# A change to a kernel

A Trainium2 kernel in Tile. Each change is traced through the code before it is run; then its result is given, and at the end why.

## The inputs

From the reference program:

~~~python
kernel_name = 'mk_cond_resid_d1_seqx_r2_855ae6'
def setup_inputs(seed: int=0):
    np.random.seed(seed)
    _w = jnp.asarray
    def _rec_inputs():
        import jax
        import jax.numpy as jnp
        _rk = jax.random.key(seed)
        x = -0.000125 + 0.9999 * jax.random.normal(jax.random.fold_in(_rk, 1), (8, 512, 1024), jnp.float32)
        _lenS = 512 - jax.random.randint(jax.random.fold_in(_rk, 7), (8,), 0, max(1, 512 // 4) + 1, jnp.int32)
        _lenS2 = 512 - jax.random.randint(jax.random.fold_in(_rk, 8), (8,), 0, max(1, 512 // 4) + 1, jnp.int32)
        cond_2048 = 7.82532e-05 + 0.0100527 * jax.random.normal(jax.random.fold_in(_rk, 11), (8, 1024), jnp.float32)
        return (x, cond_2048)
    x, cond_2048 = _rec_inputs()
    def _L0_cond_setup():
        import jax, jax.numpy as jnp
        import numpy as np
        NUM_BLOCKS = 8
        NUM_LAYERS = 4
        EPS = 1e-06
        key = jax.random.key(seed)
        ks = jax.random.split(key, 6)
        B, S, H = (4, 2048, 1024)
        inputs = jax.random.normal(ks[0], (B, S, H), dtype=jnp.float32)
        query_vectors = jax.random.normal(ks[1], (NUM_LAYERS, H), dtype=jnp.float32) * 0.01
        lim = float(np.sqrt(6.0 / (H + H)))
        Wk = jax.random.uniform(ks[2], (H, H), minval=-lim, maxval=lim, dtype=jnp.float32)
        Wo = jax.random.uniform(ks[3], (H, H), minval=-lim, maxval=lim, dtype=jnp.float32)
        rms_weight = jnp.ones((H,), dtype=jnp.float32)
        ln_gamma = jnp.ones((H,), dtype=jnp.float32)
        ln_beta = jnp.zeros((H,), dtype=jnp.float32)
        return {'inputs': inputs, 'layer_idx': 1, 'rms_weight': rms_weight, 'query_vectors': query_vectors, 'Wk': Wk, 'Wo': Wo, 'ln_gamma': ln_gamma, 'ln_beta': ln_beta}
    _L0_cond_all = _L0_cond_setup()
    _L0_cond_in = {k: v for k, v in _L0_cond_all.items() if k in ('rms_weight', 'Wk', 'Wo', 'ln_gamma', 'ln_beta')}
    del _L0_cond_all
    return {'x': x, 'cond_2048': cond_2048, 'L0_cond_rms_weight': _L0_cond_in['rms_weight'], 'L0_cond_Wk': _L0_cond_in['Wk'], 'L0_cond_Wo': _L0_cond_in['Wo'], 'L0_cond_ln_gamma': _L0_cond_in['ln_gamma'], 'L0_cond_ln_beta': _L0_cond_in['ln_beta']}
~~~

## The kernel

This version passes the check below. Parts that the changes do not touch are left out, as marked.

~~~python
from contextlib import ExitStack
import concourse.bass as bass
import concourse.tile as tile
from concourse import mybir
from concourse._compat import with_exitstack
F32 = mybir.dt.float32
BF16 = mybir.dt.bfloat16
AF = mybir.ActivationFunctionType
ALU = mybir.AluOpType
AX = mybir.AxisListType
P = 128
EPS = 1e-6
BIG = 1e30
LAYER = 1
NBLK = 8
GROUPS=(2,2,2,2)
SLOTS = {"x": 14, "A": 2, "big": 3, "s": 2, "lt": 2, "pr": 1, "tab": 2, "blkT": 1,
         "bss": 1, "sm": 1, "sk": 1, "sum": 8, }
KINDS = "AAAAAAAA" + "A" * 24
UNITS=[[(1,"P"),(1,"P"),(2,"P")],[(2,"P"),(2,"P")],[(2,"P"),(2,"P")],[(2,"P"),(1,"P"),(1,"P")]]
LAT = 0.15
EARLY = 0.3
ATT = (1000, 44, 60, 76)
PITCH = 2.45
class Buf:
    def __init__(self, fam, shape, dtype, name, turn=None):
        self.fam, self.shape, self.dtype, self.name, self.turn = fam, shape, dtype, name, turn
        self.users, self.slot, self.t = [], None, None
class Step:
    def __init__(self, name, eng, dur, fn, after, bufs, early, tail):
        self.name, self.eng, self.dur, self.fn = name, eng, dur, fn
        self.after, self.bufs, self.early, self.tail = list(after), list(bufs), early, tail
        self.next, self.due, self.start, self.end, self.fix, self.cap = [], 1e9, None, None, None, 1e9
class Plan:
    def __init__(self, slots):
        self.steps, self.slots = [], dict(slots)
    def add(self, name, eng, dur, fn, after=(), bufs=(), early=0.0, tail=0.0):
        s = Step(name, eng, dur, fn, [a for a in after if a is not None], bufs, early, tail)
        for a in s.after:
            a.next.append(s)
        for b in s.bufs:
            b.users.append(s)
        self.steps.append(s)
        return s
    def order(self):
# ... lines 46 to 48 left out
        rank = {s: min(s.due - s.dur, s.cap) if s.fix is None else s.fix for s in self.steps}
        waiting = {s: len(s.after) for s in self.steps}
        free = {e: 0.0 for e in ("PE", "ACT", "DVE", "POOL", "SP")}
        room = {f: list(range(n)) for f, n in self.slots.items()}
        left = {}
        ready = [s for s in self.steps if not waiting[s]]
        at = {s: 0.0 for s in ready}
        running, done, now = [], [], 0.0
# ... lines 57 to 60 left out
        def fits(s):
            need = {}
            for b in s.bufs:
                if b.slot is None:
                    need[b.fam] = need.get(b.fam, 0) + 1
                    if b.turn is not None and b.turn > min(turns[b.fam]):
                        return False
            return all(len(room[f]) >= n for f, n in need.items())
        while len(done) < len(self.steps):
# ... lines 70 to 76 left out
            while moved:
                moved = False
                for e in free:
# ... lines 80 to 101 left out
                    for n in s.next:
                        waiting[n] -= 1
                        lag = 0.05 if n.eng == e and e != "SP" else LAT + s.tail
                        at[n] = max(at.get(n, 0.0), s.end + lag)
                        if not waiting[n]:
                            ready.append(n)
            later = [t for t in free.values() if t > now + 1e-9] + [at[s] for s in ready if at[s] > now + 1e-9]
# ... lines 109 to 126 left out
):
    nc = tc.nc
    B, S, H = x.shape
    HC = H // P
    QU = H // 4
    HF = QU // 2
    RT = 2
    VEC = 2
    assert sum(GROUPS) == B
    const = ctx.enter_context(tc.tile_pool(name="const", bufs=1))
    flow = ctx.enter_context(tc.tile_pool(name="flow", bufs=1))
    ps = ctx.enter_context(tc.tile_pool(name="ps", bufs=1, space=bass.MemoryType.PSUM))
    ctx.enter_context(tc.manual_schedule())
    plan = Plan(SLOTS)
    def flat(t):
        return t.rearrange("p a b -> p (a b)")
    def buf(fam, shape, name, dtype=F32, turn=None):
        return Buf(fam, shape, dtype, name, turn)
    def T(b):
        if b.t is None:
            pool = ps if b.fam in ("big", "s") else flow
            b.t = pool.tile(b.shape, b.dtype, tag=f"{b.fam}_{b.slot}", name=b.name)
        return b.t
    def fixed(shape, name, dtype=F32):
        return const.tile(shape, dtype, tag=name, name=name)
    xf = x.rearrange("b s h -> (b s) h")
    of = out.rearrange("b s h -> (b s) h")
    groups, at = [], 0
    for n, g in enumerate(GROUPS):
        lo, hi = at * S, (at + g) * S
# ... lines 157 to 162 left out
    sizes = sorted(set(GROUPS))
    GR, BR = 30, 31
    ident = fixed([P, P], "ident")
    diag4 = fixed([P, 32], "diag4")
    gbq = fixed([P, QU], "gbq")
    qw = fixed([P, QU], "qw")
    gam = fixed([P, H], "gam")
    junk = fixed([P, H], "junk", BF16)
    eps_t = fixed([P, 1], "eps_t")
    half_t = fixed([P, 4 * RT], "half_t")
    b_gq = Buf("tab", [P, QU], F32, "gamq")
    own = fixed([P, groups[0]["g"]], "own")
    xs = fixed([P, groups[0]["rows"], 2], "xs")
    pst = fixed([P, 2], "pst")
    bnt = fixed([P, 2, 6], "bnt")
    junkd = fixed([P, H], "junkd", BF16)
    pickgb = fixed([P, 2, P], "pickgb") if 4 in sizes else None
    b_v = Buf("A", [P, 4, QU], F32, "wq")
    b_w = Buf("A", [P, 6, P], F32, "wide")
    wq = lambda i: T(b_v)[:, i, :]
    blk = {g: fixed([P, 32], f"blk{g}") for g in sizes}
    b_s = Buf("A", [P, 4, P], F32, "spread")
    band = {g: fixed([P, P], f"band{g}") for g in sizes}
    pick = {g: fixed([P, 2, P], f"pick{g}") for g in sizes}
    far = {g: fixed([P, 32], f"far{g}") for g in sizes}
    stat = {n: [fixed([P, RT, 2, 32], f"stat{n}_{i}") for i in range(2)] for n in sorted({min(n, 1) * G["g"] for n, G in enumerate(groups)})}
    wkT = fixed([P, HC, H], "wkT")
    woT = fixed([P, HC, H], "woT")
    pool = nc.gpsimd
    def keep(v, pattern, base, mult, op=ALU.is_ge, fill=0.0):
        pool.affine_select(out=v, in_=v, pattern=pattern, compare_op=op, fill=fill, base=base, channel_multiplier=mult)
    def within(v, steps, base, width, fill=0.0):
        keep(v, steps, base, 1, fill=fill)
        keep(v, [[-s, n] for s, n in steps], width - 1 - base, -1, fill=fill)
    def spots(v, pattern, base, fill=1.0):
        keep(v, pattern, base, 1, ALU.not_equal, fill)
    def c_first():
        pool.memset(T(b_v), 0.0)
        pool.memset(gbq, 0.0)
        pool.memset(ident, 0.0)
        spots(ident, [[-1, P]], 0)
    def c_blk(g):
        pool.memset(blk[g], 1.0)
        within(blk[g], [[-16 // g, 32]], 0, 16 // g)
    def c_small():
        pool.memset(eps_t, EPS)
        pool.memset(half_t, -0.5)
        pool.memset(diag4, 0.0)
        for j in range(4):
            spots(diag4, [[-1, 32]], -32 * j)
        pool.memset(T(b_w), 0.0)
        for i, base in ((4, 0), (5, -GR)):
            spots(T(b_w)[:, i, :].rearrange("p (j m) -> p j m", j=4), [[-32, 4], [0, 32]], base)
        spots(T(b_w)[:, 0:4, :], [[-32, 4], [0, P]], -GR)
    def c_far(g):
        pool.memset(far[g], 0.0)
        for j in range(4):
            lo = far[g][32 * j : 32 * j + 32, : NBLK * g].rearrange("p (b n) -> p b n", n=NBLK)
            within(lo, [[-8, g], [0, NBLK]], 0, 8, fill=-BIG)
    def c_spread(g):
        pool.memset(T(b_s), 1.0)
        within(T(b_s).rearrange("p j (m i) -> p j m i", m=g), [[-32, 4], [-8, g], [0, P // g]], 0, 8)
    def c_band(g):
        pool.memset(band[g], 0.0)
        for h in range(2):
            lo = band[g][32 * h : 32 * h + 32].rearrange("p (m i) -> p m i", m=g)
            spots(lo, [[-1, g], [0, P // g]], -VEC)
    def c_pick(g):
        pool.memset(pick[g], 0.0)
        for k in range(2):
            v = pick[g][:, k, :].rearrange("p (r i m) -> p r i m", r=2, i=2)
            u = v[:, :, :, VEC : VEC + g]
            pool.memset(u, 1.0)
            within(u, [[0, 2], [-64, 2], [-8, g]], -32 * k, 8)
            if g == 4:
                pool.memset(pickgb[:, k, :], 0.0)
                v = pickgb[:, k, :].rearrange("p (r i m) -> p r i m", r=2, i=2)
            spots(v[:, :, :, 0:1], [[0, 2], [-64, 2], [0, 1]], -32 * k - GR, fill=-1.0 / H)
            spots(v[:, :, :, 1:2], [[0, 2], [-64, 2], [0, 1]], -32 * k - BR)
    def c_stat(g):
        if not g:
            n = groups[0]["g"]
            pool.memset(own, 1.0)
            within(own, [[-(P // n), n]], 0, P // n)
        for t in stat[g]:
            pool.memset(t, 0.0)
            pool.memset(t[:, :, :, 1:2], 1.0)
            if not g:
                continue
            v = t[:, :, :, VEC : VEC + g]
            pool.memset(v, -1.0)
            within(v, [[0, RT], [0, 2], [-(P // g), g]], 0, P // g)
    first = plan.add("c_first", "POOL", 1.0, c_first, bufs=[b_v])
    c_b = {g: plan.add(f"c_blk{g}", "POOL", 0.5, lambda g=g: c_blk(g)) for g in sizes}
    small = plan.add("c_small", "POOL", 3.0, c_small, bufs=[b_w])
    c_f = {g: plan.add(f"c_far{g}", "POOL", 1.5, lambda g=g: c_far(g)) for g in sizes}
    c_p = {g: plan.add(f"c_pick{g}", "POOL", 1.5, lambda g=g: c_pick(g)) for g in sizes}
    c_sp = {g: plan.add(f"c_spread{g}", "POOL", 2.0, lambda g=g: c_spread(g), bufs=[b_s]) for g in sizes[:1]}
    c_bd = {g: plan.add(f"c_band{g}", "POOL", 0.6, lambda g=g: c_band(g)) for g in sizes}
    c_st = {g: plan.add(f"c_stat{g}", "POOL", 1.2, lambda g=g: c_stat(g)) for g in stat}
    def quarters(v):
        return v.rearrange("(j k) -> j k", j=4)
    def rows(t, k):
        return t.rearrange("(j m) c -> m j c", m=32)[k]
    def load_vectors():
        nc.scalar.dma_start(out=rows(wq(0), 0), in_=quarters(cond[LAYER]))
        nc.scalar.dma_start(out=rows(wq(1), 0), in_=quarters(rms_w))
        nc.scalar.dma_start(out=rows(gbq, GR), in_=quarters(gamma))
        nc.scalar.dma_start(out=rows(gbq, BR), in_=quarters(beta))
        nc.scalar.preload_act_table_set("natural_log_exp_and_others")
    vec = plan.add("vec", "ACT", 3.0, load_vectors, [first], [b_v], tail=2.0)
    rate = 2.45
    stage, xt = {}, {}
    loads = [("w", 0, 0)] + [("x", 0, t) for t in range(groups[0]["rows"] // RT)] + [("w", 0, s) for s in (1, 2, 3)] + [("w", 1, s) for s in range(4)]
    loads += [("x", G["n"], t) for G in groups[1:] for t in range(G["rows"] // RT)]
    prev = None
    for kind, n, t in loads:
        b = buf("x", [P, RT, H], f"{kind}{n}_{t}")
        if kind == "w":
            src = (wk, wo)[n].rearrange("(q r f p) h -> f q p r h", q=2, r=2, f=2, p=P)[t // 2, t % 2]
# ... lines 283 to 295 left out
    def spread_gamma():
        for j in range(4):
            nc.tensor.matmul(T(b_g)[:, j, :], T(b_w)[:, j, :], gbq, start=True, stop=True)
    s = plan.add("pgam", "PE", 2.6, spread_gamma, [vec, small], [b_g, b_w])
    gam_ok = plan.add("gam", "ACT", 1.05, lambda: nc.scalar.copy(gam, flat(T(b_g))), [s], [b_g])
    b_h = buf("s", [P, QU], "pgq")
    s = plan.add("pgq", "PE", 0.7, lambda: nc.tensor.matmul(T(b_h), T(b_w)[:, 5, :], gbq, start=True, stop=True), [vec, small], [b_h, b_w])
    s = plan.add("gamq", "ACT", 0.4, lambda: nc.scalar.copy(T(b_gq), T(b_h)), [s], [b_h, b_gq])
    def gamq_ends():
        for j in range(4):
            keep(T(b_gq)[32 * j : 32 * j + 32, :], [[0, QU]], GR - 1, -1, fill=1.0)
    gamq_ok = plan.add("gamq1", "POOL", 1.6, gamq_ends, [s], [b_gq])
    turned = {}
    def turn(which, s):
        sb, ld = stage[which, s]
        wT = (wkT, woT)[which].rearrange("p c (q f k) -> p c q f k", q=4, f=2)
        parts = []
        for h4 in range(2):
            pt = buf("big", [P, 4, RT * P], f"pt{which}_{s}_{h4}")
            def go(h4=h4, pt=pt):
                for c in range(4):
                    for r in range(RT):
                        nc.tensor.transpose(
                            T(pt)[:, c, r * P : (r + 1) * P], T(sb)[:, r, bass.ts(4 * h4 + c, P)], ident
                        )
            def evac(h4=h4, pt=pt):
                dst = wT[:, 4 * h4 : 4 * h4 + 4, 2 * (s % 2) : 2 * (s % 2) + 2, s // 2, :]
                src = T(pt).rearrange("p c (r k) -> p c r k", r=RT)
                (nc.scalar.copy if h4 == 0 else nc.vector.tensor_copy)(dst, src)
            a = plan.add(f"tr{which}_{s}_{h4}", "PE", 1.04, go, [ld, first], [sb, pt])
            parts.append(plan.add(
                f"ev{which}_{s}_{h4}", ("ACT", "DVE")[h4], (1.0, 1.2)[h4], evac, [a], [pt]
            ))
        turned[which, s] = parts
# ... lines 330 to 334 left out
    def attention(G):
        n, g, early = G["n"], G["g"], 2.0
        NB = NBLK * g
        def add(*a, **k):
            st = plan.add(*a, early=EARLY, **k)
            st.cap = ATT[n]
            return st
        bs = buf("s", [P, QU], f"bs{n}")
        nt = G["rows"] // RT
        last = groups[n - 1]["pc_ok"] if n else None
        for t in range(nt):
            xb, ld = xt[n, t]
            def sums(t=t, xb=xb):
                for r in range(RT):
                    for j in range(4):
                        nc.tensor.matmul(
                            T(bs)[32 * j : 32 * j + 32, :], blk[g], T(xb)[:, r, bass.ts(j, QU)],
                            start=(t == 0 and r == 0), stop=(t == nt - 1 and r == RT - 1),
                        )
            last = add(f"bs{n}_{t}", "PE", 1.0, sums, [ld, c_b[g], last], [bs, xb])
        bss = buf("bss", [P, QU], f"bss{n}")
        a = add(f"bss{n}", "ACT", 0.4, lambda: nc.scalar.copy(T(bss), T(bs)), [last], [bs, bss])
        pblk = buf("s", [P, 2, P], f"pblk{n}")
        def to_columns():
            for c in range(2):
                nc.tensor.transpose(T(pblk)[:, c, :], T(bss)[:, bass.ts(c, P)], ident)
        a = add(f"pblk{n}", "PE", 0.42, to_columns, [a, first], [pblk, bss])
        blkT = buf("blkT", [P, 2, 4, 32], f"blkT{n}")
# ... lines 363 to 365 left out
        )
        def product(dst, wT, qs, lo, hi, cs=(0, HC)):
            for c in range(*cs):
                for j in qs:
                    nc.tensor.matmul(
                        dst[32 * j : 32 * j + 32, lo:hi], T(blkT)[:, c % 2, c // 2, :],
                        wT[:, c, j * QU + lo : j * QU + hi], start=(c == 0), stop=(c == HC - 1),
                    )
        keys = buf("s", [P, QU], f"keys{n}")
        parts = ((0, HF, (0, HC), (0, 1)), (HF, QU, (0, HC), (2, 3)))
        if n:
            parts = [(0, QU, (2 * i, 2 * i + 2), range(4)) for i in range(4)]
        k = None
        for i, (lo, hi, cs, need) in enumerate(parts):
            k = add(
                f"keys{n}_{i}", "PE", 3.8 / len(parts),
                lambda lo=lo, hi=hi, cs=cs: product(T(keys), wkT, range(4), lo, hi, cs),
                [cols, k, *(p for s in need for p in turned[0, s])], [keys, blkT],
            )
        sm = buf("sm", [P, 68], f"sm{n}")
        sk = buf("sk", [P, 2], f"sk{n}")
        ss = lambda: T(sm)[:, 0:1]
        rk = lambda: T(sm)[:, 1 : 1 + NB]
# ... lines 389 to 403 left out
        def over_partitions():
            nc.tensor.matmul(row(0), ss().to_broadcast([P, P]), diag4[:, :NB], start=True, stop=True)
            nc.tensor.matmul(row(1), T(sk)[:, 0:1].to_broadcast([P, P]), diag4[:, :NB], start=True, stop=False)
            nc.tensor.matmul(row(1), ident, far[g][:, :NB], start=False, stop=True)
        pc_ok = add(f"pc{n}", "PE", 0.82, over_partitions, [a1, a2, small, c_f[g]], [pc, sm, sk])
        G["pc_ok"] = pc_ok
        def rms():
            nc.scalar.activation(lv(), row(0), AF.Ln, bias=eps_t, scale=1.0 / H)
            nc.scalar.activation(rk(), lv(), AF.Exp, scale=-0.5)
        a = add(f"rk{n}", "ACT", 0.5, rms, [pc_ok], [pc, sm])
        def scores():
            nc.vector.scalar_tensor_tensor(row(2), row(1), -1.0, rk(), ALU.mult, ALU.mult)
            nc.vector.tensor_reduce(T(sk)[:, 0:1], row(2), AX.X, ALU.min)
# ... lines 417 to 422 left out
        def weights():
            nc.vector.reciprocal(one(17), one(16))
            nc.vector.scalar_tensor_tensor(
                row(1), row(0), one(17), diag4[:, :NB], ALU.mult, ALU.mult, accum_out=wc()
            )
        w_ok = add(f"wt{n}", "DVE", 0.5, weights, [a], [pc, sk])
        V = buf("s", [P, QU], f"V{n}")
        pr = buf("pr", [P, QU], f"pr{n}")
        pb = buf("big", [P, 4, QU], f"pb{n}")
        ptab = buf("s", [P, 2, QU], f"ptab{n}")
        tab = buf("tab", [P, 2 * QU], f"tab{n}")
        G["pb"], G["tab"] = pb, tab
        def scaled(lo, hi):
            if g == 4:
                nc.vector.tensor_scalar(T(pr)[:, lo:hi], T(V)[:, lo:hi], wc(), None, ALU.mult)
            else:
                nc.vector.scalar_tensor_tensor(
                    T(pr)[:, lo:hi], T(V)[:, lo:hi], wc(), gbq[:, lo:hi], ALU.mult, ALU.add
                )
        def spread_out(lo, hi):
            for j in range(4):
                nc.tensor.matmul(T(pb)[:, j, lo:hi], T(b_s)[:, j, :], T(pr)[:, lo:hi], start=True, stop=True)
        def spread_tab():
            for h in range(2):
                r = slice(32 * h, 32 * h + 32)
                nc.tensor.matmul(flat(T(pb)[:, 2 * h : 2 * h + 2, :]), band[g][r, :], T(tab)[r, :], start=True, stop=True)
        v = None
        ends = []
        if n == 0:
            c = None
            for f in range(2):
                v = add(
                    f"V{n}_{f}", "PE", 1.9, lambda f=f: product(T(V), woT, range(4), f * HF, f * HF + HF),
                    [cols, c, pc_ok, *turned[1, 2 * f], *turned[1, 2 * f + 1]], [V, blkT],
                )
                c = add(f"pr{n}_{f}", "DVE", 0.35, lambda f=f: scaled(f * HF, f * HF + HF), [v, w_ok, vec], [V, pr, sk])
                ends.append(add(
                    f"pb{n}_{f}", "PE", 1.16, lambda f=f: spread_out(f * HF, f * HF + HF), [c, c_sp[g]], [pb, pr, b_s]
                ))
        else:
            wo_ok = [p for s in range(4) for p in turned[1, s]]
            for q in range(4):
                v = add(
                    f"V{n}_{q}", "PE", 0.95,
                    lambda q=q: product(T(V), woT, range(4), 0, QU, (2 * q, 2 * q + 2)), [cols, pc_ok, v, *wo_ok], [V, blkT],
                )
            c = add(f"pr{n}", "DVE", 0.45, lambda: scaled(0, QU), [v, w_ok, vec], [V, pr, sk])
        rows_of = pr
        if n == 0:
            rows_of = buf("bss", [P, QU], f"prg{n}")
            c = add(
                f"prg{n}", "POOL", 0.65, lambda: pool.tensor_tensor(T(rows_of), T(pr), T(b_gq), ALU.mult), [c, gamq_ok],
                [rows_of, pr, b_gq],
            )
        def table():
            for k in range(2):
                nc.tensor.matmul(T(ptab)[:, k, :], pick[g][:, k, :], T(rows_of), start=True, stop=g < 4)
                if g == 4:
                    nc.tensor.matmul(T(ptab)[:, k, :], pickgb[:, k, :], gbq, start=False, stop=True)
        a = add(f"ptab{n}", "PE", 1.05 if g < 4 else 2.0, table, [c, c_p[g]], [ptab, rows_of])
        G["tab_ok"] = add(f"tab{n}", "ACT", 0.6, lambda: nc.scalar.copy(T(tab), flat(T(ptab))), [a], [ptab, tab])
        if n:
            ends = [add(f"pb{n}", "PE", 0.9, spread_tab, [G["tab_ok"], c_bd[g]], [pb, tab])]
        G["pb_ok"] = ends
        if n == 0:
            def spread_stats():
                for h in range(2):
                    nc.vector.bn_stats(out=bnt[:, h, :], in_=flat(T(pb)[:, 2 * h : 2 * h + 2, :]))
                nc.vector.bn_aggr(out=pst, in_=bnt)
                nc.vector.tensor_scalar(pst[:, 1:2], pst[:, 1:2], EPS, None, ALU.add)
            G["pst_ok"] = add("pst", "DVE", 1.7, spread_stats, ends, [pb])
    used = {g: 0 for g in stat}
    last_use = {}
    def unit(G, tiles, how):
        n, g = G["n"], G["g"]
        add = plan.add
        NU = RT * len(tiles)
        k0 = G["first"] + RT * tiles[0]
        sums = buf("sum", [P, 4, NU], f"sum{k0}")
        at = lambda i: (xt[n, tiles[i // RT]][0], i % RT)
        X = lambda i: T(at(i)[0])[:, at(i)[1], :]
        sq, ys = [], []
        if n == 0:
            dotted(G, tiles, how, sums, X)
            return
        for i in range(NU):
            xb, ld = xt[n, tiles[i // RT]]
            y = add(
                f"y{k0 + i}", "DVE", 1.15,
                lambda i=i: nc.vector.scalar_tensor_tensor(
                    X(i), X(i), 1.0, flat(T(G["pb"])), ALU.mult, ALU.add, accum_out=T(sums)[:, 0, i : i + 1]
                ), [ld, *G["pb_ok"]], [xb, sums, G["pb"]],
            )
            ys.append(y)
            sq.append(add(
                f"sq{k0 + i}", "ACT", 1.27,
                lambda i=i: nc.scalar.activation(
                    junk, X(i), AF.Square, bias=T(sums)[:, 0, i : i + 1], scale=-float(H),
                    accum_out=T(sums)[:, 1, i : i + 1],
                ), [y], [xb, sums],
            ))
        def std():
            v = T(sums)
            if how == "P":
                pool.tensor_scalar(v[:, 2, :], v[:, 1, :], 1.0 / H**3, EPS, ALU.mult, ALU.add)
                pool.tensor_tensor(v[:, 3, :], v[:, 2, :], half_t[:, :NU], ALU.pow)
            else:
                nc.scalar.activation(v[:, 2, :], v[:, 1, :], AF.Ln, bias=eps_t, scale=1.0 / H**3)
                nc.scalar.activation(v[:, 3, :], v[:, 2, :], AF.Exp, scale=-0.5)
        if how == "P":
            rs = add(f"std{k0}", "POOL", 1.3 if NU > 2 else 1.0, std, [*sq, small], [sums])
        else:
            rs = add(f"std{k0}", "ACT", 0.45, std, [*sq, small], [sums])
        for t in tiles:
            pair(G, t, sums, RT * (t - tiles[0]), ys, rs)
    def dotted(G, tiles, how, sums, X):
        add = plan.add
        NU = RT * len(tiles)
        i0 = RT * tiles[0]
        mean, var = xs[:, i0 : i0 + NU, 0], xs[:, i0 : i0 + NU, 1]
        dots = []
        for i in range(NU):
            xb, ld = xt[0, tiles[i // RT]]
            def moments(i=i):
                for h in range(2):
                    nc.vector.bn_stats(out=bnt[:, h, :], in_=X(i)[:, bass.ts(h, 2 * QU)])
                nc.vector.bn_aggr(out=xs[:, i0 + i, :], in_=bnt)
            a = add(f"xs{i0 + i}", "DVE", 1.5, moments, [ld], [xb])
            dots.append(add(
                f"y{i0 + i}", "DVE", 1.15,
                lambda i=i: nc.vector.scalar_tensor_tensor(
                    junkd, X(i), xs[:, i0 + i, 0:1], flat(T(G["pb"])), ALU.subtract, ALU.mult,
                    accum_out=T(sums)[:, 0, i : i + 1],
                ), [a, *G["pb_ok"]], [xb, sums, G["pb"]],
            ))
        def gather():
            v = T(sums)
            pool.tensor_scalar(v[:, 1, :], v[:, 0, :], 2.0 / H, pst[:, 1:2], ALU.mult, ALU.add)
            pool.tensor_tensor(v[:, 1, :], v[:, 1, :], var, ALU.add)
            pool.tensor_scalar(v[:, 0, :], mean, pst[:, 0:1], float(H), ALU.add, ALU.mult)
        def std():
            v = T(sums)
            if how == "P":
                pool.tensor_tensor(v[:, 3, :], v[:, 1, :], half_t[:, :NU], ALU.pow)
            else:
                nc.scalar.activation(v[:, 2, :], v[:, 1, :], AF.Ln)
                nc.scalar.activation(v[:, 3, :], v[:, 2, :], AF.Exp, scale=-0.5)
        a = add(f"va{i0}", "POOL", 0.65, gather, [*dots, G["pst_ok"], small], [sums])
        if how == "P":
            rs = add(f"std{i0}", "POOL", 1.0, std, [a], [sums])
        else:
            rs = add(f"std{i0}", "ACT", 0.45, std, [a], [sums])
        for t in tiles:
            pair(G, t, sums, RT * (t - tiles[0]), None, rs)
    def pair(G, t, sums, o, ys, rs):
        n, g = G["n"], G["g"]
        xb, ld = xt[n, t]
        k0 = G["first"] + RT * t
        add = plan.add
        X = lambda r: T(xb)[:, r, :]
        sg = g if n else 0
        i = used[sg] % 2
        used[sg] += 1
        st = stat[sg][i]
        seen = (lambda r: ys[o + r]) if n else (lambda r: ld)
        def means():
            v = T(sums)[:, :, o : o + RT]
            pool.tensor_tensor(
                st[:, :, :, 0], v[:, 0, :].unsqueeze(2).to_broadcast([P, RT, 2]),
                v[:, 3, :].unsqueeze(2).to_broadcast([P, RT, 2]), ALU.mult,
            )
            if n == 0:
                for h in range(2):
                    pool.tensor_tensor(
                        st[:, :, h, VEC : VEC + g], v[:, 3, :].unsqueeze(2).to_broadcast([P, RT, g]),
                        own.unsqueeze(1).to_broadcast([P, RT, g]), ALU.mult,
                    )
        a = add(f"mu{k0}", "POOL", 0.22 if n else 0.65, means, [rs, c_st[sg], last_use.get((sg, i))], [sums])
        pl = buf("s", [P, P], f"pl{k0}")
        a = add(
            f"pl{k0}", "PE", 0.35,
            lambda: nc.tensor.transpose(T(pl), st.rearrange("p r i k -> p (r i k)"), ident), [a], [pl],
        )
        last_use[sg, i] = a
        lt = buf("lt", [P, P], f"lt{k0}")
        lt_ok = add(f"lt{k0}", "ACT", 0.27, lambda: nc.scalar.copy(T(lt), T(pl)), [a], [pl, lt])
        C = [buf("big", [P, 2, 2 * QU], f"C{k0 + r}", turn=k0) for r in range(RT)]
        A = [buf("A", [P, H], f"A{k0 + r}", turn=k0 + r) for r in range(RT)]
        at_A = lambda r: T(A[r])
        if n == 0 and "G" in KINDS[k0 : k0 + RT]:
            A = [buf("x", [P, RT, H], f"A{k0}")] * RT
            at_A = lambda r: T(A[r])[:, r, :]
        scale = lambda r: T(sums)[:, 3, o + r : o + r + 1]
        kinds = KINDS[k0 : k0 + RT]
        m, need, fin = [None] * RT, [lt_ok, G["tab_ok"]], []
        for r, kind in enumerate(kinds):
            if kind in "AP":
                a = add(
# ... lines 621 to 639 left out
            elif kind == "G":
# ... lines 641 to 643 left out
                )
        def whole(r, start, stop):
            for h in range(2):
                nc.tensor.matmul(T(C[r])[:, h, :], ident, X(r)[:, bass.ts(h, 2 * QU)], start=start, stop=stop)
        for r, kind in enumerate(kinds):
            if kind == "G":
                need.append(add(
                    f"I{k0 + r}", "PE", 1.9, lambda r=r: whole(r, True, False), [seen(r)], [C[r], xb]
                ))
        def outer():
            for r, kind in enumerate(kinds):
                for h in range(2):
                    lo = 32 * (2 * r + h)
                    nc.tensor.matmul(
                        T(C[r])[:, h, :], T(lt)[lo : lo + 32, :], T(G["tab"])[lo : lo + 32, :],
                        start=kind != "G", stop=kind != "P",
                    )
        c = add(f"C{k0}", "PE", 1.1, outer, need, [*C, lt, G["tab"]])
        for r, kind in enumerate(kinds):
            if kind == "G":
                fin.append(add(
                    f"f{k0 + r}", "DVE", 1.15,
                    lambda r=r: nc.vector.scalar_tensor_tensor(
                        X(r), at_A(r), scale(r), flat(T(C[r])), ALU.mult, ALU.add
                    ), [c, m[r]], [C[r], A[r], xb, sums],
                ))
            elif kind == "P":
# ... lines 671 to 673 left out
                ))
            else:
                fin.append(add(
                    f"f{k0 + r}", "DVE", 1.15,
                    lambda r=r: nc.vector.tensor_tensor(X(r), X(r), flat(T(C[r])), ALU.add), [c, m[r]], [C[r], xb],
                ))
        st_ = add(
            f"st{k0}", "SP", rate, lambda: nc.sync.dma_start(out=G["out_v"][t], in_=T(xb)), fin, [xb], tail=1.8,
        )
        st_.due = 60.0 + PITCH * (k0 + 2)
    for G in groups:
        attention(G)
        at = 0
        for n, how in UNITS[G["n"]]:
            unit(G, list(range(at, at + n)), how)
            at += n
# ... lines 690 to 693 left out
    block_attn_resid_kernel.plan = done
_INS = [
    "x", "cond_2048", "L0_cond_rms_weight", "L0_cond_Wk", "L0_cond_Wo", "L0_cond_ln_gamma", "L0_cond_ln_beta",
]
_OUTS = [((8, 512, 1024), "float32")]
def kernel(**inputs):
# ... lines 700 to 706 left out
    for name in _INS:
        a = _np.ascontiguousarray(inputs[name])
        arrays[f"in_{name}_dram"] = a
        args.append(nc.dram_tensor(f"in_{name}_dram", a.shape, _mybir.dt.from_np(a.dtype), kind="ExternalInput").ap())
    for i, (shape, dtype) in enumerate(_OUTS):
        dt = _mybir.dt.from_np(_np.dtype(dtype))
        args.append(nc.dram_tensor(f"out_{i}_dram", shape, dt, kind="ExternalOutput").ap())
# ... lines 714 to 719 left out
~~~

## The check

Each version is built for the chip and then run in the instruction-level simulator with its race detector on. The run must end, and the outputs must be finite and agree with the reference within bounds. A version can fail by a data race, a semaphore race, a deadlock, NaN or inf, wrong values, a read of memory that it has not written, or a refusal by the build. The simulator fills memory that was never written with NaN and refuses most reads of bytes that still belong to an earlier tile. Tile gives a tile its slot at its first write; tiles of one tag take their slots in the order in which the code first writes them, while other ready work may be reordered; a deadlock over slots is found when the kernel is built.

## Change 1, to the kernel above

~~~diff
--- before.py
+++ after.py
@@ -13,11 +13,15 @@
 BIG = 1e30
 LAYER = 1
 NBLK = 8
-GROUPS=(2,2,2,2)
-SLOTS = {"x": 14, "A": 2, "big": 3, "s": 2, "lt": 2, "pr": 1, "tab": 2, "blkT": 1,
+GROUPS = (2, 2, 4)
+SLOTS = {"x": 13, "A": 2, "big": 3, "s": 2, "lt": 2, "pr": 1, "tab": 2, "blkT": 1,
          "bss": 1, "sm": 1, "sk": 1, "sum": 8, }
-KINDS = "AAAAAAAA" + "A" * 24
-UNITS=[[(1,"P"),(1,"P"),(2,"P")],[(2,"P"),(2,"P")],[(2,"P"),(2,"P")],[(2,"P"),(1,"P"),(1,"P")]]
+LOADS = "w00 w01 x00 x01 x02 x03 w02 w03 w10 w11 w12 w13"
+WARM = 12
+FORMS = "eyy"
+STATS = "D" * 16
+KINDS = "A" * 16 + "AAAD" * 4
+UNITS = [[(2, "A")] * 2, [(2, "A")] * 2, [(2, "A")] * 4]
 LAT = 0.15
 EARLY = 0.3
 ATT = (1000, 44, 60, 76)
@@ -170,10 +174,12 @@
     junk = fixed([P, H], "junk", BF16)
     eps_t = fixed([P, 1], "eps_t")
     half_t = fixed([P, 4 * RT], "half_t")
-    b_gq = Buf("tab", [P, QU], F32, "gamq")
-    own = fixed([P, groups[0]["g"]], "own")
-    xs = fixed([P, groups[0]["rows"], 2], "xs")
-    pst = fixed([P, 2], "pst")
+    dots = [G for G in groups if FORMS[G["n"]] == "e"]
+    gamq = {g == 4: fixed([P, QU], f"gamq{g}") for g in {G["g"] for G in dots}}
+    own = {g: fixed([P, g], f"own{g}") for g in {G["g"] for G in dots}}
+    for G in dots:
+        G["xs"] = fixed([P, G["rows"], 4], f"xs{G['n']}")
+        G["pst"] = fixed([P, 2], f"pst{G['n']}")
     bnt = fixed([P, 2, 6], "bnt")
     junkd = fixed([P, H], "junkd", BF16)
     pickgb = fixed([P, 2, P], "pickgb") if 4 in sizes else None
@@ -181,11 +187,15 @@
     b_w = Buf("A", [P, 6, P], F32, "wide")
     wq = lambda i: T(b_v)[:, i, :]
     blk = {g: fixed([P, 32], f"blk{g}") for g in sizes}
-    b_s = Buf("A", [P, 4, P], F32, "spread")
-    band = {g: fixed([P, P], f"band{g}") for g in sizes}
+    direct = sorted({G["g"] for G in groups if not G["n"] or G in dots})
+    spread = {g: fixed([P, 4, P], f"spread{g}") for g in direct}
+    band = {g: fixed([P, P], f"band{g}") for g in sorted({G["g"] for G in groups[1:] if G not in dots})}
     pick = {g: fixed([P, 2, P], f"pick{g}") for g in sizes}
     far = {g: fixed([P, 32], f"far{g}") for g in sizes}
-    stat = {n: [fixed([P, RT, 2, 32], f"stat{n}_{i}") for i in range(2)] for n in sorted({min(n, 1) * G["g"] for n, G in enumerate(groups)})}
+    stat = {
+        k: [fixed([P, RT, 2, 32], f"stat{k[0]}{k[1]}_{i}") for i in range(2)]
+        for k in sorted({(FORMS[G["n"]], G["g"]) for G in groups})
+    }
     wkT = fixed([P, HC, H], "wkT")
     woT = fixed([P, HC, H], "woT")
     pool = nc.gpsimd
@@ -220,8 +230,8 @@
             lo = far[g][32 * j : 32 * j + 32, : NBLK * g].rearrange("p (b n) -> p b n", n=NBLK)
             within(lo, [[-8, g], [0, NBLK]], 0, 8, fill=-BIG)
     def c_spread(g):
-        pool.memset(T(b_s), 1.0)
-        within(T(b_s).rearrange("p j (m i) -> p j m i", m=g), [[-32, 4], [-8, g], [0, P // g]], 0, 8)
+        pool.memset(spread[g], 1.0)
+        within(spread[g].rearrange("p j (m i) -> p j m i", m=g), [[-32, 4], [-8, g], [0, P // g]], 0, 8)
     def c_band(g):
         pool.memset(band[g], 0.0)
         for h in range(2):
@@ -239,27 +249,25 @@
                 v = pickgb[:, k, :].rearrange("p (r i m) -> p r i m", r=2, i=2)
             spots(v[:, :, :, 0:1], [[0, 2], [-64, 2], [0, 1]], -32 * k - GR, fill=-1.0 / H)
             spots(v[:, :, :, 1:2], [[0, 2], [-64, 2], [0, 1]], -32 * k - BR)
-    def c_stat(g):
-        if not g:
-            n = groups[0]["g"]
-            pool.memset(own, 1.0)
-            within(own, [[-(P // n), n]], 0, P // n)
-        for t in stat[g]:
+    def c_stat(form, g):
+        if form == "e":
+            pool.memset(own[g], 1.0)
+            within(own[g], [[-(P // g), g]], 0, P // g)
+        for t in stat[form, g]:
             pool.memset(t, 0.0)
             pool.memset(t[:, :, :, 1:2], 1.0)
-            if not g:
-                continue
-            v = t[:, :, :, VEC : VEC + g]
-            pool.memset(v, -1.0)
-            within(v, [[0, RT], [0, 2], [-(P // g), g]], 0, P // g)
+            if form == "y":
+                v = t[:, :, :, VEC : VEC + g]
+                pool.memset(v, -1.0)
+                within(v, [[0, RT], [0, 2], [-(P // g), g]], 0, P // g)
     first = plan.add("c_first", "POOL", 1.0, c_first, bufs=[b_v])
     c_b = {g: plan.add(f"c_blk{g}", "POOL", 0.5, lambda g=g: c_blk(g)) for g in sizes}
     small = plan.add("c_small", "POOL", 3.0, c_small, bufs=[b_w])
     c_f = {g: plan.add(f"c_far{g}", "POOL", 1.5, lambda g=g: c_far(g)) for g in sizes}
     c_p = {g: plan.add(f"c_pick{g}", "POOL", 1.5, lambda g=g: c_pick(g)) for g in sizes}
-    c_sp = {g: plan.add(f"c_spread{g}", "POOL", 2.0, lambda g=g: c_spread(g), bufs=[b_s]) for g in sizes[:1]}
-    c_bd = {g: plan.add(f"c_band{g}", "POOL", 0.6, lambda g=g: c_band(g)) for g in sizes}
-    c_st = {g: plan.add(f"c_stat{g}", "POOL", 1.2, lambda g=g: c_stat(g)) for g in stat}
+    c_sp = {g: plan.add(f"c_spread{g}", "POOL", 2.0, lambda g=g: c_spread(g)) for g in spread}
+    c_bd = {g: plan.add(f"c_band{g}", "POOL", 0.6, lambda g=g: c_band(g)) for g in band}
+    c_st = {k: plan.add(f"c_stat{k[0]}{k[1]}", "POOL", 1.2, lambda k=k: c_stat(*k)) for k in stat}
     def quarters(v):
         return v.rearrange("(j k) -> j k", j=4)
     def rows(t, k):
@@ -273,7 +281,7 @@
     vec = plan.add("vec", "ACT", 3.0, load_vectors, [first], [b_v], tail=2.0)
     rate = 2.45
     stage, xt = {}, {}
-    loads = [("w", 0, 0)] + [("x", 0, t) for t in range(groups[0]["rows"] // RT)] + [("w", 0, s) for s in (1, 2, 3)] + [("w", 1, s) for s in range(4)]
+    loads = [(c[0], int(c[1]), int(c[2])) for c in LOADS.split()]
     loads += [("x", G["n"], t) for G in groups[1:] for t in range(G["rows"] // RT)]
     prev = None
     for kind, n, t in loads:
@@ -300,11 +308,20 @@
     gam_ok = plan.add("gam", "ACT", 1.05, lambda: nc.scalar.copy(gam, flat(T(b_g))), [s], [b_g])
     b_h = buf("s", [P, QU], "pgq")
     s = plan.add("pgq", "PE", 0.7, lambda: nc.tensor.matmul(T(b_h), T(b_w)[:, 5, :], gbq, start=True, stop=True), [vec, small], [b_h, b_w])
-    s = plan.add("gamq", "ACT", 0.4, lambda: nc.scalar.copy(T(b_gq), T(b_h)), [s], [b_h, b_gq])
-    def gamq_ends():
-        for j in range(4):
-            keep(T(b_gq)[32 * j : 32 * j + 32, :], [[0, QU]], GR - 1, -1, fill=1.0)
-    gamq_ok = plan.add("gamq1", "POOL", 1.6, gamq_ends, [s], [b_gq])
+    gamq_ok = {}
+    for k in gamq:
+        gamq_ok[k] = plan.add(f"gamq{k}", "ACT", 0.4, lambda k=k: nc.scalar.copy(gamq[k], T(b_h)), [s], [b_h])
+    if False in gamq:
+        def gamq_ends():
+            for j in range(4):
+                keep(gamq[False][32 * j : 32 * j + 32, :], [[0, QU]], GR - 1, -1, fill=1.0)
+        gamq_ok[False] = plan.add("gamq1", "POOL", 1.6, gamq_ends, [gamq_ok[False]])
+    b_u = buf("big", [P, 4, P], "unread")
+    def warm():
+        for i in range(WARM):
+            nc.tensor.matmul(T(b_u)[:, i % 4, :], ident, ident, start=True, stop=True)
+    if WARM:
+        plan.add("warm", "PE", 4.6, warm, [first], [b_u])
     turned = {}
     def turn(which, s):
         sb, ld = stage[which, s]
@@ -351,7 +368,7 @@
                             T(bs)[32 * j : 32 * j + 32, :], blk[g], T(xb)[:, r, bass.ts(j, QU)],
                             start=(t == 0 and r == 0), stop=(t == nt - 1 and r == RT - 1),
                         )
-            last = add(f"bs{n}_{t}", "PE", 1.0, sums, [ld, c_b[g], last], [bs, xb])
+            last = add(f"bs{n}_{t}", "PE", 1.05, sums, [ld, c_b[g], last], [bs, xb])
         bss = buf("bss", [P, QU], f"bss{n}")
         a = add(f"bss{n}", "ACT", 0.4, lambda: nc.scalar.copy(T(bss), T(bs)), [last], [bs, bss])
         pblk = buf("s", [P, 2, P], f"pblk{n}")
@@ -378,7 +395,7 @@
         k = None
         for i, (lo, hi, cs, need) in enumerate(parts):
             k = add(
-                f"keys{n}_{i}", "PE", 3.8 / len(parts),
+                f"keys{n}_{i}", "PE", 3.88 / len(parts),
                 lambda lo=lo, hi=hi, cs=cs: product(T(keys), wkT, range(4), lo, hi, cs),
                 [cols, k, *(p for s in need for p in turned[0, s])], [keys, blkT],
             )
@@ -441,7 +458,7 @@
                 )
         def spread_out(lo, hi):
             for j in range(4):
-                nc.tensor.matmul(T(pb)[:, j, lo:hi], T(b_s)[:, j, :], T(pr)[:, lo:hi], start=True, stop=True)
+                nc.tensor.matmul(T(pb)[:, j, lo:hi], spread[g][:, j, :], T(pr)[:, lo:hi], start=True, stop=True)
         def spread_tab():
             for h in range(2):
                 r = slice(32 * h, 32 * h + 32)
@@ -452,27 +469,29 @@
             c = None
             for f in range(2):
                 v = add(
-                    f"V{n}_{f}", "PE", 1.9, lambda f=f: product(T(V), woT, range(4), f * HF, f * HF + HF),
+                    f"V{n}_{f}", "PE", 1.94, lambda f=f: product(T(V), woT, range(4), f * HF, f * HF + HF),
                     [cols, c, pc_ok, *turned[1, 2 * f], *turned[1, 2 * f + 1]], [V, blkT],
                 )
                 c = add(f"pr{n}_{f}", "DVE", 0.35, lambda f=f: scaled(f * HF, f * HF + HF), [v, w_ok, vec], [V, pr, sk])
                 ends.append(add(
-                    f"pb{n}_{f}", "PE", 1.16, lambda f=f: spread_out(f * HF, f * HF + HF), [c, c_sp[g]], [pb, pr, b_s]
+                    f"pb{n}_{f}", "PE", 1.16, lambda f=f: spread_out(f * HF, f * HF + HF), [c, c_sp[g]], [pb, pr]
                 ))
         else:
             wo_ok = [p for s in range(4) for p in turned[1, s]]
             for q in range(4):
                 v = add(
-                    f"V{n}_{q}", "PE", 0.95,
+                    f"V{n}_{q}", "PE", 0.97,
                     lambda q=q: product(T(V), woT, range(4), 0, QU, (2 * q, 2 * q + 2)), [cols, pc_ok, v, *wo_ok], [V, blkT],
                 )
             c = add(f"pr{n}", "DVE", 0.45, lambda: scaled(0, QU), [v, w_ok, vec], [V, pr, sk])
+            if G in dots:
+                ends = [add(f"pb{n}", "PE", 1.85, lambda: spread_out(0, QU), [c, c_sp[g]], [pb, pr])]
         rows_of = pr
-        if n == 0:
+        if G in dots:
             rows_of = buf("bss", [P, QU], f"prg{n}")
             c = add(
-                f"prg{n}", "POOL", 0.65, lambda: pool.tensor_tensor(T(rows_of), T(pr), T(b_gq), ALU.mult), [c, gamq_ok],
-                [rows_of, pr, b_gq],
+                f"prg{n}", "POOL", 0.65, lambda: pool.tensor_tensor(T(rows_of), T(pr), gamq[g == 4], ALU.mult),
+                [c, gamq_ok[g == 4]], [rows_of, pr],
             )
         def table():
             for k in range(2):
@@ -481,17 +500,18 @@
                     nc.tensor.matmul(T(ptab)[:, k, :], pickgb[:, k, :], gbq, start=False, stop=True)
         a = add(f"ptab{n}", "PE", 1.05 if g < 4 else 2.0, table, [c, c_p[g]], [ptab, rows_of])
         G["tab_ok"] = add(f"tab{n}", "ACT", 0.6, lambda: nc.scalar.copy(T(tab), flat(T(ptab))), [a], [ptab, tab])
-        if n:
-            ends = [add(f"pb{n}", "PE", 0.9, spread_tab, [G["tab_ok"], c_bd[g]], [pb, tab])]
+        if n and G not in dots:
+            ends = [add(f"pb{n}", "PE", 1.12, spread_tab, [G["tab_ok"], c_bd[g]], [pb, tab])]
         G["pb_ok"] = ends
-        if n == 0:
+        if G in dots:
+            pst = G["pst"]
             def spread_stats():
                 for h in range(2):
                     nc.vector.bn_stats(out=bnt[:, h, :], in_=flat(T(pb)[:, 2 * h : 2 * h + 2, :]))
                 nc.vector.bn_aggr(out=pst, in_=bnt)
                 nc.vector.tensor_scalar(pst[:, 1:2], pst[:, 1:2], EPS, None, ALU.add)
-            G["pst_ok"] = add("pst", "DVE", 1.7, spread_stats, ends, [pb])
-    used = {g: 0 for g in stat}
+            G["pst_ok"] = add(f"pst{n}", "DVE", 1.7, spread_stats, ends, [pb])
+    used = {k: 0 for k in stat}
     last_use = {}
     def unit(G, tiles, how):
         n, g = G["n"], G["g"]
@@ -502,7 +522,7 @@
         at = lambda i: (xt[n, tiles[i // RT]][0], i % RT)
         X = lambda i: T(at(i)[0])[:, at(i)[1], :]
         sq, ys = [], []
-        if n == 0:
+        if G in dots:
             dotted(G, tiles, how, sums, X)
             return
         for i in range(NU):
@@ -537,24 +557,47 @@
             pair(G, t, sums, RT * (t - tiles[0]), ys, rs)
     def dotted(G, tiles, how, sums, X):
         add = plan.add
+        n, xs, pst = G["n"], G["xs"], G["pst"]
         NU = RT * len(tiles)
         i0 = RT * tiles[0]
+        k0 = G["first"] + i0
         mean, var = xs[:, i0 : i0 + NU, 0], xs[:, i0 : i0 + NU, 1]
-        dots = []
-        for i in range(NU):
-            xb, ld = xt[0, tiles[i // RT]]
-            def moments(i=i):
-                for h in range(2):
-                    nc.vector.bn_stats(out=bnt[:, h, :], in_=X(i)[:, bass.ts(h, 2 * QU)])
-                nc.vector.bn_aggr(out=xs[:, i0 + i, :], in_=bnt)
-            a = add(f"xs{i0 + i}", "DVE", 1.5, moments, [ld], [xb])
-            dots.append(add(
-                f"y{i0 + i}", "DVE", 1.15,
-                lambda i=i: nc.vector.scalar_tensor_tensor(
-                    junkd, X(i), xs[:, i0 + i, 0:1], flat(T(G["pb"])), ALU.subtract, ALU.mult,
-                    accum_out=T(sums)[:, 0, i : i + 1],
-                ), [a, *G["pb_ok"]], [xb, sums, G["pb"]],
-            ))
+        dot = []
+        for t in range(len(tiles)):
+            xb, ld = xt[n, tiles[t]]
+            two = range(RT * t, RT * t + RT)
+            if STATS[(k0 + RT * t) // RT] == "D":
+                def moments(i):
+                    for h in range(2):
+                        nc.vector.bn_stats(out=bnt[:, h, :], in_=X(i)[:, bass.ts(h, 2 * QU)])
+                    nc.vector.bn_aggr(out=xs[:, i0 + i, 0:2], in_=bnt)
+                ok = [add(f"xs{k0 + i}", "DVE", 1.5, lambda i=i: moments(i), [ld], [xb]) for i in two]
+            else:
+                ok = []
+                for i in two:
+                    v = xs[:, i0 + i, :]
+                    a = add(
+                        f"xa{k0 + i}", "ACT", 1.27,
+                        lambda i=i, v=v: nc.scalar.activation(junk, X(i), AF.Copy, accum_out=v[:, 2:3]), [ld], [xb],
+                    )
+                    ok.append(add(
+                        f"xb{k0 + i}", "ACT", 1.27,
+                        lambda i=i, v=v: nc.scalar.activation(
+                            junk, X(i), AF.Square, bias=v[:, 2:3], scale=-float(H), accum_out=v[:, 3:4]
+                        ), [a], [xb],
+                    ))
+                def moments(i):
+                    nc.scalar.mul(xs[:, i0 + i : i0 + i + RT, 0], xs[:, i0 + i : i0 + i + RT, 2], 1.0 / H)
+                    nc.scalar.mul(xs[:, i0 + i : i0 + i + RT, 1], xs[:, i0 + i : i0 + i + RT, 3], 1.0 / H**3)
+                ok = [add(f"xs{k0 + RT * t}", "ACT", 0.45, lambda t=t: moments(RT * t), ok)]
+            for i in two:
+                dot.append(add(
+                    f"y{k0 + i}", "DVE", 1.15,
+                    lambda i=i: nc.vector.scalar_tensor_tensor(
+                        junkd, X(i), xs[:, i0 + i, 0:1], flat(T(G["pb"])), ALU.subtract, ALU.mult,
+                        accum_out=T(sums)[:, 0, i : i + 1],
+                    ), [*ok, *G["pb_ok"]], [xb, sums, G["pb"]],
+                ))
         def gather():
             v = T(sums)
             pool.tensor_scalar(v[:, 1, :], v[:, 0, :], 2.0 / H, pst[:, 1:2], ALU.mult, ALU.add)
@@ -567,11 +610,11 @@
             else:
                 nc.scalar.activation(v[:, 2, :], v[:, 1, :], AF.Ln)
                 nc.scalar.activation(v[:, 3, :], v[:, 2, :], AF.Exp, scale=-0.5)
-        a = add(f"va{i0}", "POOL", 0.65, gather, [*dots, G["pst_ok"], small], [sums])
+        a = add(f"va{k0}", "POOL", 0.65, gather, [*dot, G["pst_ok"], small], [sums])
         if how == "P":
-            rs = add(f"std{i0}", "POOL", 1.0, std, [a], [sums])
+            rs = add(f"std{k0}", "POOL", 1.0, std, [a], [sums])
         else:
-            rs = add(f"std{i0}", "ACT", 0.45, std, [a], [sums])
+            rs = add(f"std{k0}", "ACT", 0.45, std, [a], [sums])
         for t in tiles:
             pair(G, t, sums, RT * (t - tiles[0]), None, rs)
     def pair(G, t, sums, o, ys, rs):
@@ -580,24 +623,24 @@
         k0 = G["first"] + RT * t
         add = plan.add
         X = lambda r: T(xb)[:, r, :]
-        sg = g if n else 0
+        sg = (FORMS[n], g)
         i = used[sg] % 2
         used[sg] += 1
         st = stat[sg][i]
-        seen = (lambda r: ys[o + r]) if n else (lambda r: ld)
+        seen = (lambda r: ld) if G in dots else (lambda r: ys[o + r])
         def means():
             v = T(sums)[:, :, o : o + RT]
             pool.tensor_tensor(
                 st[:, :, :, 0], v[:, 0, :].unsqueeze(2).to_broadcast([P, RT, 2]),
                 v[:, 3, :].unsqueeze(2).to_broadcast([P, RT, 2]), ALU.mult,
             )
-            if n == 0:
+            if G in dots:
                 for h in range(2):
                     pool.tensor_tensor(
                         st[:, :, h, VEC : VEC + g], v[:, 3, :].unsqueeze(2).to_broadcast([P, RT, g]),
-                        own.unsqueeze(1).to_broadcast([P, RT, g]), ALU.mult,
+                        own[g].unsqueeze(1).to_broadcast([P, RT, g]), ALU.mult,
                     )
-        a = add(f"mu{k0}", "POOL", 0.22 if n else 0.65, means, [rs, c_st[sg], last_use.get((sg, i))], [sums])
+        a = add(f"mu{k0}", "POOL", 0.65 if G in dots else 0.22, means, [rs, c_st[sg], last_use.get((sg, i))], [sums])
         pl = buf("s", [P, P], f"pl{k0}")
         a = add(
             f"pl{k0}", "PE", 0.35,
@@ -609,7 +652,7 @@
         C = [buf("big", [P, 2, 2 * QU], f"C{k0 + r}", turn=k0) for r in range(RT)]
         A = [buf("A", [P, H], f"A{k0 + r}", turn=k0 + r) for r in range(RT)]
         at_A = lambda r: T(A[r])
-        if n == 0 and "G" in KINDS[k0 : k0 + RT]:
+        if G in dots and "G" in KINDS[k0 : k0 + RT]:
             A = [buf("x", [P, RT, H], f"A{k0}")] * RT
             at_A = lambda r: T(A[r])[:, r, :]
         scale = lambda r: T(sums)[:, 3, o + r : o + r + 1]
@@ -648,7 +691,7 @@
         for r, kind in enumerate(kinds):
             if kind == "G":
                 need.append(add(
-                    f"I{k0 + r}", "PE", 1.9, lambda r=r: whole(r, True, False), [seen(r)], [C[r], xb]
+                    f"I{k0 + r}", "PE", 1.9, lambda r=r: whole(r, True, False), [seen(r), *G["pb_ok"]], [C[r], xb]
                 ))
         def outer():
             for r, kind in enumerate(kinds):
@@ -658,7 +701,7 @@
                         T(C[r])[:, h, :], T(lt)[lo : lo + 32, :], T(G["tab"])[lo : lo + 32, :],
                         start=kind != "G", stop=kind != "P",
                     )
-        c = add(f"C{k0}", "PE", 1.1, outer, need, [*C, lt, G["tab"]])
+        c = add(f"C{k0}", "PE", 1.14, outer, need, [*C, lt, G["tab"]])
         for r, kind in enumerate(kinds):
             if kind == "G":
                 fin.append(add(
@@ -677,10 +720,16 @@
                     f"f{k0 + r}", "DVE", 1.15,
                     lambda r=r: nc.vector.tensor_tensor(X(r), X(r), flat(T(C[r])), ALU.add), [c, m[r]], [C[r], xb],
                 ))
-        st_ = add(
+        if k0 + RT == S * B // P:
+            for r in range(RT):
+                add(
+                    f"st{k0 + r}", "SP", rate / 2, lambda r=r: nc.sync.dma_start(out=G["out_v"][t][:, r], in_=X(r)),
+                    [fin[r]], [xb], tail=1.8,
+                ).due = 60.0 + PITCH * (k0 + 1 + r)
+            return
+        add(
             f"st{k0}", "SP", rate, lambda: nc.sync.dma_start(out=G["out_v"][t], in_=T(xb)), fin, [xb], tail=1.8,
-        )
-        st_.due = 60.0 + PITCH * (k0 + 2)
+        ).due = 60.0 + PITCH * (k0 + 2)
     for G in groups:
         attention(G)
         at = 0
~~~

### Trace

1. The diff, hunk by hunk.
- Constants: `GROUPS` (2,2,4), x slots 14→13, new `LOADS`, `WARM`, `FORMS`, `STATS`, `KINDS`, `UNITS`.
- Tiles: `gamq`, `own`, `xs`, `pst` per form; `spread` becomes fixed; `band` only for g=4; `stat` keyed by (form, g).
- Constant builders: `c_spread`, `c_stat`, and their plan steps.
- Load list from a string; `gamq` copies; a `warm` step on a `big` buffer.
- `attention`: group 1 joins the dotted form. Group 2 is the g=4 "y" form.
- `dotted`: group-relative `xs`, optional ACT statistics. `pair`: keys renamed. The last store is split by row. Durations change.

2. SBUF bytes per partition, small tiles rounded up to 32.
- Fixed before: ident 512, diag4 128, gbq 1024, qw 1024, gam 4096, junk 2048, eps/half/own 96, xs 64, pst 32, bnt 64, junkd 2048, blk 128, band 512, pick 1024, far 128, stat 2048, wkT and woT 65536. Sum 80512.
- Flow before: x 14·8192=114688, A 8192, lt 1024, pr 1024, tab 4096, blkT 1024, bss 1024, sm 288, sk 32, sum at most 512. Sum at most 131904. Total at most 212416 of about 212992.
- Added: gamq 1024, xs 192, pst 32, pickgb 1024, blk4 128, spread 2048, pick4 1024, far4 128, which is 5600. Removed: 8192.
- New total 209824, leaving 3168. It fits.

3. PSUM. `big` is [P,4,QU] fp32 = 4096 bytes, two banks, three slots: 6 banks. `s` has two one-bank slots: 8 in all. `unread` is 2048 bytes inside a `big` slot. Does `warm` harm anything? It waits on `first`, which writes `ident`. Each of its 12 matmuls has `start=True`, column block i%4, and accumulates nothing, so clearing the bank's written-bits loses no sum. Nobody reads it, and a later owner of the slot starts its own groups.

4. Loads. The string gives w00 w01, x00–x03, w02 w03, w10–w13: all eight weight stages and group 0's 8/2=4 tiles. Then come group 1's 4 tiles and group 2's 16/2=8. Can 13 slots starve group 2's sums, which need all eight tiles? The first 12 loads include 8 weight stages that free after their transposes. The 13 slots then hold 4+4+5 tiles. The missing three wait on group 0's stores, which depend only on group 0's and the weights' work. Groups 1 and 2 together hold 12. No cycle there.

5. Slots of `s` and `big`. `bs2` may hold one `s` slot while awaiting loads; `pl` tiles of group 0 and `V1` pass through the other, each freed by a copy or `scaled`. If `pb1` and `pb2` are both alive, one `big` slot remains and a C pair needs two. Both `pb` are released by `y` steps and `pst`, which need no C. For an "AA" pair `fits` demands both C slots together, and `turn` orders the pairs. The middle of `order` is partly left out; the printed dependencies show no loop. The `sum` family has 8 slots for 2+2+4=8 units.

6. Group membership by `G in dots`. Identity matches at once for groups 0 and 1. For a non-member the comparison is of dicts: group 2 lacks `xs` and `pst`, and at each use the earlier dicts are longer or differ in `n`. The dict's construction is left out; no printed value makes two equal.

7. `gamq`. The keys are {False}. ACT copies `b_h`, POOL sets rows above 29 to 1 (29−p<0), and `gamq_ok[False]` is overwritten with that POOL step. `prg` waits on it for both g=2 groups. Rows 30 and 31 of `pr` keep gamma and beta.

8. `spread`. It is written by `c_spread(2)` and read in `spread_out` after `c_sp[g]`, by both groups. It picks rows 32j+8m..+8 for m<2, so rows 30 and 31 stay out of `pb`. `band` has key 4 only; its sole reader is group 2's `spread_tab`, with `c_bd[4]`.

9. Group 2, g=4. It has 16 rows per partition, so a 64-token block is 4 partitions.
- `blk[4]`: step 16//4=4, width 4, 32 columns for 32 blocks. Right.
- `far[4]`: 4·8=32 columns, rows 8b..8b+7 of each quadrant left at 0. Right. `rk` is sm[1:33]; a second such span ends near 66 of 68. The definitions of `lv`, `row` and `one` are left out.
- Do batch 3's rows 24..31 collide with GR=30 and BR=31? `scaled` for g==4 adds no `gbq`. `c_pick` memsets `pickgb[:, k, :]` and redirects `v`, so the two spots land in `pickgb`; `table` uses `stop=g < 4` and closes with `pickgb` against `gbq`. The two matmuls per k are consecutive, and k=1's start comes after k=0's group has ended. It closes.
- `band[4]`: p−2−m=0, 32 output partitions per batch, matching tab row 32h+2+m.

10. `stat`. Keys are ("e",2) and ("y",4). The "y" tiles get −1 on own-batch columns 2..5, width 32; the "e" ones start at 0 and `means` fills columns 2..3. `own[2]` is written under `c_stat("e",2)`, which `mu` awaits.

11. `dotted`. Group 1's second unit: tiles 2,3, i0=4, k0=12; `xs` columns 4..7 of 8; `STATS` index at most 7, "D". `moments` is redefined per tile and bound late, but every definition is alike and i is passed in. `bn_aggr` writes two of four fields; fields 2 and 3 are never read. `bnt` is shared by DVE steps, and Tile tracks those dependencies. Mean and var are strided reads of written fields. `pst` is bound per call of `attention` and per call of `dotted`.

12. `how="A"`. Dotted std takes Ln of var+2·cov+var+EPS, positive, then Exp(−0.5·). The "y" form uses `eps_t` as bias after scale 1/H³. `v[:, 2]` is written before it is read. The Trainium skill's ScalarE activation page puts Ln and Exp in one set, the one preloaded.

13. `KINDS`: 16+16=32 letters. Kind "D" occurs at tiles 19, 23, 27, 31. Its branch would lie between the "AP" branch and `elif kind == "G"`, in lines left out. The final step for "D" is the printed `else`, adding C after `m[r]`; `outer` gives it start and stop True. `A[r]` may stay unused, and then takes no slot.

14. Split store. Only k0=30 gives k0+2=32. Row r is stored from `X(r)` to `out_v[t][:, r]`, both [P,H], after `fin[r]`. Together they cover the tile, and the early `return` skips only the whole-tile store. All other pairs store as before.

15. Weighing. No printed line fails. The riskiest new access is group 2's table, where batch 3's value rows meet the gamma and beta rows; `pickgb` with the `g == 4` branch of `scaled` closes it. What remains is the unseen "D" branch and the unseen part of `order`. The forecast is a pass.

Verdict before the run: it passes the check (chance of passing: 87 in 100).

### Result

The version passed the check.

## Why change 1 passed

A near version read memory that it had not written, or went out of bounds:

~~~text
RuntimeError: Attempt to read data for sbuf tensor xs1_78 (id: 18) accessed memory that's uninitialized
~~~

From that version to this one:

~~~diff
--- before.py
+++ after.py
@@ -19,7 +19,7 @@
 LOADS = "w00 w01 x00 x01 x02 x03 w02 w03 w10 w11 w12 w13"
 WARM = 12
-FORMS = "eey"
-STATS = "DDDDDADADDDDDDDD"
-KINDS = "DDAAAAAAGGAAAAGG" + "AAAD" * 4
+FORMS = "eyy"
+STATS = "D" * 16
+KINDS = "A" * 16 + "AAAD" * 4
 UNITS = [[(2, "A")] * 2, [(2, "A")] * 2, [(2, "A")] * 4]
 LAT = 0.15
~~~

The place most easily broken is the late binding in `dotted`. Each "D" step is planned as `lambda i=i: moments(i)`; only `i` is fixed, while `moments` is looked up when the planned step runs, so the last definition in the unit serves every tile. `STATS = "D" * 16` makes all definitions the same `bn_stats`/`bn_aggr` body. `FORMS = "eyy"` also leaves group 0 alone in `dots`, so no `xs1` exists.

In the near version `FORMS = "eey"` put group 1 in `dotted`. Its first unit has k0=8: tile 0 takes `STATS[4]`, "D", and tile 1 takes `STATS[5]`, "A". Tile 0's steps then call the "A" body, whose first `nc.scalar.mul` reads `xs[:, i0 + i : i0 + i + RT, 2]`. For i=0 that is rows 0 and 1, but `xa` steps write field 2 only for rows 2 and 3. The message names `xs1_78`; this first read is the likely one, since no instruction is named. The second unit (indices 6 "D", 7 "A") has the same fault. The deciding rule, that a closure looks a name up at call time, is Python's; the code shows the deferred calls, and the message confirms the unwritten read.

On a chip. No chip run of this version is shown, and a pass in the simulator leaves that open.

The trace in hindsight. Step 11 decided it: "every definition is alike" closes the late binding. Its setting is wrong, because `FORMS` is "eyy" and only group 0 is dotted.
- 1, 6: "group 1 joins the dotted form", "groups 0 and 1": group 0 only. Step 1's "`band` only for g=4" is also false: `band` is built for g=2 and g=4.
- 2: added "5600", total "209824", leaving "3168": 6976, 211200, 1792; a third `stat` pair and `band[2]` remain, `xs1` and `pst1` do not exist.
- 5: `pb` freed by "`pst`": `pb0` only.
- 7, 8: "both" groups: group 0; `band` has keys 2 and 4, and group 1 also uses `spread_tab`.
- 10: keys lack ("y",2).
- 11: "Group 1's second unit", index "at most 7": group 0's, at most 3.

Steps 5, 6, 9 and 13 lean on left-out lines; the pass settles those for the simulator.

To carry over. When a loop redefines a local function and defers calls through lambdas that capture only the index, check whether the selector string mixes branches within one call; and read the form string letter by letter before deciding which groups take each path.
